# Raw multi-engine kernel for the profile adapter and expert MLP: hi/lo fp32r matmuls, staged weight pieces and a software pipeline over 16 token blocks

A Trainium2 kernel in raw Bass, reviewed for correctness before it was run.

## The reference

~~~python
import numpy as np
import jax
import jax.numpy as jnp
def _softmax(x, axis=-1):
    return jax.nn.softmax(x, axis=axis)
def _gelu(x):
    return jax.nn.gelu(x, approximate=True)
def _silu(x):
    return jax.nn.silu(x)
def _sigmoid(x):
    return jax.nn.sigmoid(x)
def _layernorm(x, axis=-1, eps=1e-05):
    m = jnp.mean(x, axis=axis, keepdims=True)
    v = jnp.var(x, axis=axis, keepdims=True)
    return (x - m) / jnp.sqrt(v + eps)
def _scatter_add(tgt, idx, src, axis=0):
    return tgt.at[idx].add(src)
def _segment_sum(src, seg, n):
    return jax.ops.segment_sum(src, seg, n)
kernel_name = 'mk_cond_resid_d2_seqx_r2_9675d6'
def setup_inputs(seed: int=0):
    np.random.seed(seed)
    _w = jnp.asarray
    def _rec_inputs():
        import jax
        import jax.numpy as jnp
        _rk = jax.random.key(seed)
        x = 7.971e-05 + 1 * jax.random.normal(jax.random.fold_in(_rk, 1), (8, 1024, 512), jnp.float32)
        _lenS = 1024 - jax.random.randint(jax.random.fold_in(_rk, 7), (8,), 0, max(1, 1024 // 4) + 1, jnp.int32)
        _lenS2 = 1024 - jax.random.randint(jax.random.fold_in(_rk, 8), (8,), 0, max(1, 1024 // 4) + 1, jnp.int32)
        itok_B_0_6 = jax.random.randint(jax.random.fold_in(_rk, 11), (8,), 0, 7, jnp.int32)
        itok_B_0_15 = jax.random.randint(jax.random.fold_in(_rk, 12), (8,), 0, 16, jnp.int32)
        return (x, itok_B_0_6, itok_B_0_15)
    x, itok_B_0_6, itok_B_0_15 = _rec_inputs()
    def _L0_cond_setup():
        import jax, jax.numpy as jnp
        import numpy as np
        N_PROFILES = 8
        HIDDEN = 512
        BOTTLENECK = 128
        EPS = 1e-05
        key = jax.random.key(seed)
        ks = jax.random.split(key, 8)
        B, S, H, K, P = (16, 1024, HIDDEN, BOTTLENECK, N_PROFILES)
        down_w = jax.random.normal(ks[0], (P, H, K), dtype=jnp.float32) * (1.0 / np.sqrt(H))
        down_b = jax.random.normal(ks[1], (P, K), dtype=jnp.float32) * 0.01
        up_w = jax.random.normal(ks[2], (P, K, H), dtype=jnp.float32) * (1.0 / np.sqrt(K))
        up_b = jax.random.normal(ks[3], (P, H), dtype=jnp.float32) * 0.01
        ln_g = jnp.ones((P, H), dtype=jnp.float32)
        ln_b = jnp.zeros((P, H), dtype=jnp.float32)
        hidden = jax.random.normal(ks[4], (B, S, H), dtype=jnp.float32)
        profile_ids = jax.random.randint(ks[5], (B,), 0, P)
        return {'hidden': hidden, 'profile_ids': profile_ids, 'down_w': down_w, 'down_b': down_b, 'up_w': up_w, 'up_b': up_b, 'ln_g': ln_g, 'ln_b': ln_b}
    _L0_cond_all = _L0_cond_setup()
    _L0_cond_in = {k: v for k, v in _L0_cond_all.items() if k in ('down_w', 'down_b', 'up_w', 'up_b', 'ln_g', 'ln_b')}
    del _L0_cond_all
    def _L1_cond_setup():
        import jax, jax.numpy as jnp
        import numpy as np
        B, N, DIM = (32, 512, 512)
        HID = 2048
        PART = 128
        OUT = 512
        SHARED = OUT - PART
        E = 16
        key = jax.random.key(seed)
        ks = jax.random.split(key, 8)
        s = 0.02
        return {'x': jax.random.normal(ks[0], (B, N, DIM), dtype=jnp.float32), 'indices': jax.random.randint(ks[1], (B,), 0, E, dtype=jnp.int64), 'fc1_w': jax.random.normal(ks[2], (HID, DIM), dtype=jnp.float32) * s, 'fc1_b': jnp.zeros((HID,), dtype=jnp.float32), 'fc2_w': jax.random.normal(ks[3], (SHARED, HID), dtype=jnp.float32) * s, 'fc2_b': jnp.zeros((SHARED,), dtype=jnp.float32), 'experts_w': jax.random.normal(ks[4], (E, PART, HID), dtype=jnp.float32) * s, 'experts_b': jnp.zeros((E, PART), dtype=jnp.float32)}
    _L1_cond_all = _L1_cond_setup()
    _L1_cond_in = {k: v for k, v in _L1_cond_all.items() if k in ('fc1_w', 'fc1_b', 'fc2_w', 'fc2_b', 'experts_w', 'experts_b')}
    del _L1_cond_all
    return {'x': x, 'itok_B_0_6': itok_B_0_6, 'itok_B_0_15': itok_B_0_15, 'L0_cond_down_w': _L0_cond_in['down_w'], 'L0_cond_down_b': _L0_cond_in['down_b'], 'L0_cond_up_w': _L0_cond_in['up_w'], 'L0_cond_up_b': _L0_cond_in['up_b'], 'L0_cond_ln_g': _L0_cond_in['ln_g'], 'L0_cond_ln_b': _L0_cond_in['ln_b'], 'L1_cond_fc1_w': _L1_cond_in['fc1_w'], 'L1_cond_fc1_b': _L1_cond_in['fc1_b'], 'L1_cond_fc2_w': _L1_cond_in['fc2_w'], 'L1_cond_fc2_b': _L1_cond_in['fc2_b'], 'L1_cond_experts_w': _L1_cond_in['experts_w'], 'L1_cond_experts_b': _L1_cond_in['experts_b']}
def reference(x, itok_B_0_6, itok_B_0_15, L0_cond_down_w, L0_cond_down_b, L0_cond_up_w, L0_cond_up_b, L0_cond_ln_g, L0_cond_ln_b, L1_cond_fc1_w, L1_cond_fc1_b, L1_cond_fc2_w, L1_cond_fc2_b, L1_cond_experts_w, L1_cond_experts_b):
    import jax
    import jax.numpy as jnp
    def _L0_cond_ref(hidden, profile_ids, down_w, down_b, up_w, up_b, ln_g, ln_b):
        import jax, jax.numpy as jnp
        import numpy as np
        N_PROFILES = 8
        HIDDEN = 512
        BOTTLENECK = 128
        EPS = 1e-05
        Wd = down_w[profile_ids]
        bd = down_b[profile_ids][:, None]
        Wu = up_w[profile_ids]
        bu = up_b[profile_ids][:, None]
        g = ln_g[profile_ids][:, None]
        b = ln_b[profile_ids][:, None]
        z = jax.nn.relu(jnp.einsum('bsh,bhk->bsk', hidden, Wd) + bd)
        y = hidden + jnp.einsum('bsk,bkh->bsh', z, Wu) + bu
        mu = jnp.mean(y, axis=-1, keepdims=True)
        var = jnp.mean(jnp.square(y - mu), axis=-1, keepdims=True)
        return (y - mu) * jax.lax.rsqrt(var + EPS) * g + b
    def _L1_cond_ref(x, indices, fc1_w, fc1_b, fc2_w, fc2_b, experts_w, experts_b):
        import jax, jax.numpy as jnp
        import numpy as np
        B, N, DIM = (32, 512, 512)
        HID = 2048
        PART = 128
        OUT = 512
        SHARED = OUT - PART
        E = 16
        h = jax.nn.gelu(jnp.einsum('bnd,hd->bnh', x, fc1_w) + fc1_b, approximate=False)
        shared = jnp.einsum('bnh,sh->bns', h, fc2_w) + fc2_b
        We = experts_w[indices]
        be = experts_b[indices]
        expert_x = jnp.einsum('bnh,bph->bnp', h, We) + be[:, None, :]
        return jnp.concatenate([shared, expert_x], axis=-1)
    x = x + _L0_cond_ref(x, itok_B_0_6, L0_cond_down_w, L0_cond_down_b, L0_cond_up_w, L0_cond_up_b, L0_cond_ln_g, L0_cond_ln_b)
    x = x + _L1_cond_ref(x, itok_B_0_15, L1_cond_fc1_w, L1_cond_fc1_b, L1_cond_fc2_w, L1_cond_fc2_b, L1_cond_experts_w, L1_cond_experts_b)
    return x
_drawn_inputs = setup_inputs
def setup_inputs(seed=0):
    import zlib
    import numpy as np
    out = dict(_drawn_inputs(seed))
    spreads = {'L0_cond_ln_g': (1.0, 0.2),
     'L0_cond_ln_b': (0.0, 0.1),
     'L1_cond_fc1_b': (0.0, 0.271),
     'L1_cond_fc2_b': (0.0, 0.1),
     'L1_cond_experts_b': (0.0, 0.339)}
    factors = {'L0_cond_down_b': 8.0, 'L0_cond_up_b': 8.0}
    for name, (base, spread) in spreads.items():
        noise = np.random.default_rng([zlib.crc32(name.encode()), seed]).standard_normal(out[name].shape)
        drawn = base * np.exp(spread * noise) if base else spread * noise
        out[name] = jnp.asarray(drawn.astype(out[name].dtype))
    for name, factor in factors.items():
        out[name] = (out[name] * factor).astype(out[name].dtype)
    return out
~~~

## The kernel

A first version; none has passed the check yet.

The kernel fuses a profile-selected bottleneck adapter with layer norm and a 2048-wide GELU MLP whose last 128 output channels come from a per-sequence expert. Each fp32 operand is split into an fp32r high and low part, and three matmuls recover near-fp32 products. The work runs in 512-token blocks: while the MLP of one block runs, the adapter of the next is interleaved at fixed steps. Weights stay in SBUF, and they enter through six staging slots that ScalarE (high part) and GpSimd (low part) drain under running semaphore counts.

~~~python
import concourse.bass as bass
from concourse import mybir
from contextlib import ExitStack
P = 128
BATCH, SEQ, D = 8, 1024, 512
NPROF, NEXP = 8, 16
HID, SHARED = 2048, 384
TB = 512
NBLK = BATCH * SEQ // TB
PER_SEQ = SEQ // TB
C = D // P
T = TB // P
J = HID // P
LAG = 2
PIECE = 512
STAGES = 6
W1_PIECES = HID * D // P // PIECE
W2_PIECES = HID * SHARED // P // PIECE
EXP_PIECES = HID * (D - SHARED) // P // PIECE
JQ = J // EXP_PIECES
EPS = 1e-5
XSPLIT_AT = {3: (0, 1), 5: (2,), 6: (3,)}
DOWN_AT = {4: (0,), 5: (1,), 6: (2,), 7: (3,)}
Z_AT = 8
UP_AT = {9: (0, 1), 10: (2, 3)}
Y_AT = {10: (0, 1), 11: (2, 3)}
RSTD_AT = 11
NORM_AT = 12
TRANSPOSE_AT = {13: (0, 1), 14: (2, 3)}
X1_AT = {14: (0, 1), 15: (2, 3)}
PROFILE_AT = 13
EXPERT_AT = {6: 0, 10: 1, 14: 2}
def _first_pieces():
    order = {-1: [("down", 0), ("up", 0), ("w1", 0), ("w1", 1)]}
    sent = 0
    for j in range(J):
        order[j] = [("w1", j + 2)] if j + 2 < J else []
        if j % JQ == 0:
            order[j].append(("exp", j // JQ))
        while sent * PIECE < (j + 1) * SHARED:
            order[j].append(("w2", sent))
            sent += 1
    return order
FIRST_PIECES = _first_pieces()
FIRST_INDEX = {}
for _step in range(-1, J):
    for _item in FIRST_PIECES[_step]:
        FIRST_INDEX[_item] = len(FIRST_INDEX)
N_FIRST = len(FIRST_INDEX)
NEXT_ORDER = [("down", 0), ("up", 0), ("exp", 0), ("exp", 1), ("exp", 2), ("exp", 3)]
def build(nc, x, x_t, itok_prof, itok_exp, down_w, up_w, prof_vecs, up_b, w1, w2, exp_w,
          exp_b, const_vecs, out_t):
    fp32, fp32r = mybir.dt.float32, mybir.dt.float32r
    ALU, ACT = mybir.AluOpType, mybir.ActivationFunctionType
    ctx = ExitStack()
    with ctx:
        def sb(name, shape, dt=fp32):
            return ctx.enter_context(nc.sbuf_tensor(name, shape, dt))
        def sem(name):
            return ctx.enter_context(nc.semaphore(name))
        w1_s = sb("w1_s", [P, 2, J * C * P], fp32r)
        w2_s = sb("w2_s", [P, 2, J * SHARED], fp32r)
        exp_s = sb("exp_s", [P, 2, J * P], fp32r)
        down_s = sb("down_s", [P, 2, C * P], fp32r)
        up_s = sb("up_s", [P, 2, D], fp32r)
        stage = sb("stage", [P, STAGES, PIECE])
        x_rows = sb("x_rows", [P, T, D])
        x_cols = sb("x_cols", [P, PER_SEQ, C, TB])
        xs = sb("xs", [P, 2, 2, TB], fp32r)
        x1_s = sb("x1_s", [P, 2, C, TB], fp32r)
        z_raw = sb("z_raw", [P, TB])
        h_raw = sb("h_raw", [P, 2, TB])
        h_s = sb("h_s", [P, 3, 2, TB], fp32r)
        prof_v = sb("prof_v", [P, 1 + 2 * C])
        bup = sb("bup", [P, D])
        const_v = sb("const_v", [P, J + SHARED // P])
        exp_v = sb("exp_v", [P, 1])
        ident = sb("ident", [P, P])
        stats = sb("stats", [P, T, 6])
        mean_var = sb("mean_var", [P, T, 2])
        var_eps = sb("var_eps", [P, T])
        rstd = sb("rstd", [P, T])
        neg_half = sb("neg_half", [P, T])
        acc = [ctx.enter_context(nc.psum_tensor(f"acc{o}", [P, TB], fp32)) for o in range(C)]
        hid = [ctx.enter_context(nc.psum_tensor(f"hid{k}", [P, TB], fp32)) for k in range(2)]
        bank_a = ctx.enter_context(nc.psum_tensor("bank_a", [P, TB], fp32))
        bank_b = ctx.enter_context(nc.psum_tensor("bank_b", [P, TB], fp32))
        UP_BANK = [bank_b, bank_a, bank_b, bank_a]
        TR_BANK = [bank_b, bank_a, bank_b, bank_a]
        x_loaded, const_loaded = sem("x_loaded"), sem("const_loaded")
        xt_loaded = [sem(f"xt_loaded{c}") for c in range(C)]
        prof_loaded, exp_v_loaded = sem("prof_loaded"), sem("exp_v_loaded")
        stage_loaded = [sem(f"stage_loaded{s}") for s in range(STAGES)]
        out_stored = [sem(f"out_stored{o}") for o in range(C)]
        stage_hi, stage_split = sem("stage_hi"), sem("stage_split")
        ident_zero, ident_ready = sem("ident_zero"), sem("ident_ready")
        xb_ready, x_hi, x_split, xtb_ready = sem("xb_ready"), sem("x_hi"), sem("x_split"), sem("xtb_ready")
        down_done, z_done, z_hi, z_split = sem("down_done"), sem("z_done"), sem("z_hi"), sem("z_split")
        up_done, y_done, stats_done, aggr_done = sem("up_done"), sem("y_done"), sem("stats_done"), sem("aggr_done")
        var_done, rstd_done, norm_done, tr_done = sem("var_done"), sem("rstd_done"), sem("norm_done"), sem("tr_done")
        x1_done, x1_hi, x1_split = sem("x1_done"), sem("x1_hi"), sem("x1_split")
        fc1_done, gelu_done, h_hi, h_split = sem("fc1_done"), sem("gelu_done"), sem("h_hi"), sem("h_split")
        fc2_done, acc_done, out_ready = sem("fc2_done"), sem("acc_done"), sem("out_ready")
        block = ctx.enter_context(nc.Block())
        def wait(eng, s, value):
            if not isinstance(value, int) or value > 0:
                eng.wait_ge(s, value)
        def plain(ap):
            return ap.bitcast(fp32)
        def piece_dst(kind, n, half):
            tensor = {"w1": w1_s, "w2": w2_s, "exp": exp_s, "down": down_s, "up": up_s}[kind]
            return tensor[:, half, n * PIECE:(n + 1) * PIECE]
        def next_index(m, v, seq0):
            return N_FIRST + len(NEXT_ORDER) * (seq0 - 1) + m + (len(NEXT_ORDER) * v if not isinstance(v, int) or v else 0)
        def stage_slot(m, seq0):
            return (N_FIRST + len(NEXT_ORDER) * (seq0 - 1) + m) % STAGES
        assert len(NEXT_ORDER) == STAGES
        def stage_uses(m, v, seq0):
            return (N_FIRST + len(NEXT_ORDER) * (seq0 - 1) + m) // STAGES + 1 + v
        def counter(v, seq0, q):
            def count(per, n, shift=0):
                fixed = per * (PER_SEQ * seq0 + q + shift) + n
                return fixed + v * (per * PER_SEQ) if not isinstance(v, int) else fixed
            return count
        @block.sync
        def _(sp):
            def load_piece(kind, n, slot, uses, src):
                sp.dma_start(stage[:, slot, :], src).then_inc(stage_loaded[slot], 16)
            def source(kind, n, prof=None, expert=None):
                if kind == "w1":
                    return w1[:, n * PIECE:(n + 1) * PIECE]
                if kind == "w2":
                    return w2[:, n * PIECE:(n + 1) * PIECE]
                if kind == "exp":
                    return exp_w[bass.ds(expert, 1), :, n * PIECE:(n + 1) * PIECE].rearrange("e p n -> (e p) n")
                w = down_w if kind == "down" else up_w
                return w[bass.ds(prof, 1), :, :].rearrange("e p n -> (e p) n")
            def load_first(item):
                k = FIRST_INDEX[item]
                wait(sp, stage_split, k + 1 - STAGES)
                load_piece(*item, k % STAGES, 0, source(*item, prof0, expert0))
            def load_next(m, v, seq0, prof, expert):
                wait(sp, stage_split, next_index(m, v, seq0) + 1 - STAGES)
                load_piece(*NEXT_ORDER[m], stage_slot(m, seq0), 0, source(*NEXT_ORDER[m], prof, expert))
            def load_profile(prof):
                sp.dma_start(prof_v[:], prof_vecs[bass.ds(prof, 1), :, :].rearrange("e p n -> (e p) n")).then_inc(prof_loaded, 16)
                sp.dma_start(bup[:], up_b[bass.ds(prof, 1), :].to_broadcast([P, D])).then_inc(prof_loaded, 16)
            def chosen(itok, n, most):
                return sp.value_load(itok[0:1, bass.ds(n, 1)], min_val=0, max_val=most)
            def block_rows(blk):
                return x[bass.ds(blk, 1), :, :].rearrange("b p n -> (b p) n").rearrange("p (t d) -> p t d", t=T)
            def block_cols(tensor, blk, c):
                return tensor[bass.ds(blk, 1), :, c, :].rearrange("b p n -> (b p) n")
            prof0 = chosen(itok_prof, 0, NPROF - 1)
            for c in range(C):
                sp.dma_start(x_cols[:, 0, c, :], block_cols(x_t, 0, c)).then_inc(xt_loaded[c], 16)
                if c == 0:
                    load_piece("down", 0, 0, 0, source("down", 0, prof0))
            load_piece("up", 0, 1, 0, source("up", 0, prof0))
            load_profile(prof0)
            sp.dma_start(x_rows[:], block_rows(0)).then_inc(x_loaded, 16)
            expert0 = chosen(itok_exp, 0, NEXP - 1)
            for item in FIRST_PIECES[-1][2:]:
                load_first(item)
            sp.dma_start(const_v[:], const_vecs).then_inc(const_loaded, 16)
            sp.dma_start(exp_v[:], exp_b[bass.ds(expert0, 1), :, :].rearrange("e p n -> (e p) n")).then_inc(exp_v_loaded, 16)
            def one_block(v, seq0, q, first, last, ids):
                count = counter(v, seq0, q)
                start = first and q == 0
                more = not (last and q == PER_SEQ - 1)
                blk = PER_SEQ * (seq0 + v) + q
                if q == 0:
                    ids["expert"] = chosen(itok_exp, seq0 + v, NEXP - 1) if not first else expert0
                    if not last:
                        ids["next_prof"] = chosen(itok_prof, seq0 + 1 + v, NPROF - 1)
                        ids["next_expert"] = chosen(itok_exp, seq0 + 1 + v, NEXP - 1)
                if more:
                    sp.wait_ge(tr_done, count(C, 0, 1))
                    sp.dma_start(x_rows[:], block_rows(blk + 1)).then_inc(x_loaded, 16)
                if not start:
                    for o in range(C):
                        sp.wait_ge(out_ready, count(C, o + 1, -1))
                        sp.dma_start(block_cols(out_t, blk - 1, o), x_cols[:, (q + 1) % 2, o, :]).then_inc(out_stored[o], 16)
                if more:
                    for c in range(C):
                        if not start:
                            sp.wait_ge(out_stored[c], count(16, 0))
                        sp.dma_start(x_cols[:, (q + 1) % 2, c, :], block_cols(x_t, blk + 1, c)).then_inc(xt_loaded[c], 16)
                if q == 0 and not first:
                    sp.dma_start(exp_v[:], exp_b[bass.ds(ids["expert"], 1), :, :].rearrange("e p n -> (e p) n")).then_inc(exp_v_loaded, 16)
                if start:
                    for j in range(J):
                        for item in FIRST_PIECES[j]:
                            load_first(item)
                if not last:
                    for m in (range(5) if q == 0 else (5,)):
                        load_next(m, v, seq0 + 1, ids["next_prof"], ids["next_expert"])
                    if q == 0:
                        sp.wait_ge(x1_done, count(C, 0, 2))
                        load_profile(ids["next_prof"])
            def sequence(v, seq0, first=False, last=False):
                ids = {}
                for q in range(PER_SEQ):
                    one_block(v, seq0, q, first, last, ids)
            sequence(0, 0, first=True)
            with sp.Fori(0, BATCH - 2) as v:
                sequence(v, 1)
            sequence(0, BATCH - 1, last=True)
            for o in range(C):
                sp.wait_ge(out_ready, C * (NBLK - 1) + o + 1)
                sp.dma_start(block_cols(out_t, NBLK - 1, o), x_cols[:, (NBLK - 1) % 2, o, :]).then_inc(out_stored[o], 16)
            for o in range(C):
                sp.wait_ge(out_stored[o], 16 * NBLK)
        @block.tensor
        def _(pe):
            def three(out, w_hi, w_lo, m_hi, m_lo, start, stop):
                nc.tensor.matmul(out, w_hi, m_hi, start=start, stop=False)
                nc.tensor.matmul(out, w_hi, m_lo, start=False, stop=False)
                return nc.tensor.matmul(out, w_lo, m_hi, start=False, stop=stop)
            def down(count, shift, c, weights):
                if c == 0:
                    wait(pe, x1_done, count(C, 0, shift))
                    if weights is not None:
                        pe.wait_ge(stage_split, weights)
                pe.wait_ge(x_split, count(C, c + 1, shift))
                k = slice(c * P, (c + 1) * P)
                three(bank_a[:], down_s[:, 0, k], down_s[:, 1, k], xs[:, c % 2, 0, :], xs[:, c % 2, 1, :],
                      c == 0, c == C - 1).then_inc(down_done, 1)
            def up(count, shift, t, weights):
                if t == 0:
                    pe.wait_ge(z_split, count(1, 1, shift))
                    if weights is not None:
                        pe.wait_ge(stage_split, weights)
                if t >= 2:
                    pe.wait_ge(y_done, count(T, t - 1, shift))
                k = slice(t * P, (t + 1) * P)
                three(UP_BANK[t][:], xs[:, 0, 0, k], xs[:, 0, 1, k], up_s[:, 0, :], up_s[:, 1, :],
                      True, True).then_inc(up_done, 1)
            def transpose(count, shift, c):
                if c == 0:
                    pe.wait_ge(norm_done, count(T, T, shift))
                if c >= 2:
                    pe.wait_ge(x1_done, count(C, c - 1, shift))
                for t in range(T):
                    ins = nc.tensor.transpose(TR_BANK[c][:, t * P:(t + 1) * P],
                                              x_rows[:, t, c * P:(c + 1) * P], ident[:])
                ins.then_inc(tr_done, 1)
            def fc1(count, j, start_block):
                wait(pe, gelu_done, count(J, j - 1))
                if start_block:
                    pe.wait_ge(stage_split, FIRST_INDEX[("w1", j)] + 1)
                for c in range(C):
                    if j == 0:
                        pe.wait_ge(x1_split, count(C, c + 1))
                    k = slice((j * C + c) * P, (j * C + c + 1) * P)
                    ins = three(hid[j % 2][:], w1_s[:, 0, k], w1_s[:, 1, k], x1_s[:, 0, c, :], x1_s[:, 1, c, :],
                                c == 0, c == C - 1)
                ins.then_inc(fc1_done, 1)
            def fc2(count, j, start_block, weights):
                pe.wait_ge(h_split, count(J, j + 1))
                if start_block:
                    last = (("w2", ((j + 1) * SHARED - 1) // PIECE), ("exp", j // JQ))
                    pe.wait_ge(stage_split, max(FIRST_INDEX[i] for i in last) + 1)
                elif weights is not None and j % JQ == 0:
                    pe.wait_ge(stage_split, weights[j // JQ])
                for o in range(C):
                    if j == 0:
                        wait(pe, out_ready, count(C, o + 1, -1))
                    if o < SHARED // P:
                        k = slice(j * SHARED + o * P, j * SHARED + (o + 1) * P)
                        w_hi, w_lo = w2_s[:, 0, k], w2_s[:, 1, k]
                    else:
                        k = slice(j * P, (j + 1) * P)
                        w_hi, w_lo = exp_s[:, 0, k], exp_s[:, 1, k]
                    ins = three(acc[o][:], w_hi, w_lo, h_s[:, j % 3, 0, :], h_s[:, j % 3, 1, :], j == 0, j == J - 1)
                    if j == J - 1:
                        ins.then_inc(acc_done, 1)
                if j < J - 1:
                    ins.then_inc(fc2_done, 1)
            zero = counter(0, 0, 0)
            for c in range(C):
                down(zero, 0, c, FIRST_INDEX[("down", 0)] + 1)
            for t in range(T):
                up(zero, 0, t, FIRST_INDEX[("up", 0)] + 1)
            pe.wait_ge(ident_ready, 1)
            for c in range(C):
                transpose(zero, 0, c)
            def sequence(v, seq0, first=False, last=False):
                for q in range(PER_SEQ):
                    count = counter(v, seq0, q)
                    start_block = first and q == 0
                    more = not (last and q == PER_SEQ - 1)
                    new_profile = more and q == PER_SEQ - 1
                    down_w_at = next_index(0, v, seq0 + 1) + 1 if new_profile else None
                    up_w_at = next_index(1, v, seq0 + 1) + 1 if new_profile else None
                    exp_at = [next_index(2 + n, v, seq0) + 1 for n in range(EXP_PIECES)] if q == 0 and not first else None
                    for j in range(J):
                        fc1(count, j, start_block)
                        if j >= LAG:
                            fc2(count, j - LAG, start_block, exp_at)
                        if more:
                            for c in DOWN_AT.get(j, ()):
                                down(count, 1, c, down_w_at)
                            for t in UP_AT.get(j, ()):
                                up(count, 1, t, up_w_at)
                            for c in TRANSPOSE_AT.get(j, ()):
                                transpose(count, 1, c)
                    for j in range(J - LAG, J):
                        fc2(count, j, start_block, exp_at)
            sequence(0, 0, first=True)
            with pe.Fori(0, BATCH - 2) as v:
                sequence(v, 1)
            sequence(0, BATCH - 1, last=True)
        @block.scalar
        def _(act):
            def piece_hi(kind, n, slot, uses):
                act.wait_ge(stage_loaded[slot], uses * 16)
                nc.scalar.activation(piece_dst(kind, n, 0), stage[:, slot, :], ACT.Copy).then_inc(stage_hi, 1)
            def first_hi(item):
                k = FIRST_INDEX[item]
                piece_hi(*item, k % STAGES, k // STAGES + 1)
            def next_hi(m, v, seq0):
                piece_hi(*NEXT_ORDER[m], stage_slot(m, seq0), stage_uses(m, v, seq0))
            def split_x(count, shift, q, c):
                act.wait_ge(xt_loaded[c], count(16, 16, shift))
                if c == 0:
                    wait(act, up_done, count(T, 0, shift))
                elif c == 1:
                    wait(act, down_done, count(C, 0, shift))
                else:
                    act.wait_ge(down_done, count(C, c - 1, shift))
                nc.scalar.activation(xs[:, c % 2, 0, :], x_cols[:, q, c, :], ACT.Copy).then_inc(x_hi, 1)
            def relu_z(count, shift):
                act.wait_ge(down_done, count(C, C, shift))
                wait(act, z_split, count(1, 0, shift))
                nc.scalar.activation(z_raw[:], bank_a[:], ACT.Relu, bias=prof_v[:, 0:1]).then_inc(z_done, 1)
            def split_x1(count, shift, q):
                for c in range(C):
                    act.wait_ge(x1_done, count(C, c + 1, shift))
                    nc.scalar.activation(x1_s[:, 0, c, :], x_cols[:, q, c, :], ACT.Copy).then_inc(x1_hi, 1)
            zero = counter(0, 0, 0)
            first_hi(("down", 0))
            for c in range(C):
                split_x(zero, 0, 0, c)
            first_hi(("up", 0))
            act.wait_ge(prof_loaded, 32)
            relu_z(zero, 0)
            for item in FIRST_PIECES[-1][2:]:
                first_hi(item)
            act.wait_ge(const_loaded, 16)
            split_x1(zero, 0, 0)
            def sequence(v, seq0, first=False, last=False):
                for q in range(PER_SEQ):
                    count = counter(v, seq0, q)
                    more = not (last and q == PER_SEQ - 1)
                    for j in range(J):
                        act.wait_ge(fc1_done, count(J, j + 1))
                        wait(act, h_split, count(J, j - 1))
                        nc.scalar.activation(h_raw[:, j % 2, :], hid[j % 2][:], ACT.Gelu,
                                             bias=const_v[:, j:j + 1]).then_inc(gelu_done, 1)
                        if first and q == 0:
                            for item in FIRST_PIECES[j]:
                                first_hi(item)
                        if j == 0 and q == 0 and not first:
                            act.wait_ge(acc_done, count(C, 0))
                            next_hi(5, v, seq0)
                        if not more:
                            continue
                        for c in XSPLIT_AT.get(j, ()):
                            split_x(count, 1, (q + 1) % 2, c)
                        if j == Z_AT:
                            if q == PER_SEQ - 1:
                                act.wait_ge(prof_loaded, 32 * (seq0 + 2) + (32 * v if not isinstance(v, int) else 0))
                            relu_z(count, 1)
                        if q == 0 and not last and j == PROFILE_AT:
                            act.wait_ge(down_done, count(C, 0, 2))
                            next_hi(0, v, seq0 + 1)
                            act.wait_ge(up_done, count(T, 0, 2))
                            next_hi(1, v, seq0 + 1)
                        if q == PER_SEQ - 1 and j in EXPERT_AT:
                            n = EXPERT_AT[j]
                            act.wait_ge(fc2_done, count(J - 1, (n + 1) * JQ))
                            next_hi(2 + n, v, seq0 + 1)
                    if more:
                        split_x1(count, 1, (q + 1) % 2)
            sequence(0, 0, first=True)
            with act.Fori(0, BATCH - 2) as v:
                sequence(v, 1)
            sequence(0, BATCH - 1, last=True)
        @block.vector
        def _(dve):
            def split_x(count, shift, q, c):
                dve.wait_ge(x_hi, count(C, c + 1, shift))
                nc.vector.tensor_tensor(xs[:, c % 2, 1, :], x_cols[:, q, c, :], plain(xs[:, c % 2, 0, :]),
                                        ALU.subtract).then_inc(x_split, 1)
            def split_z(count, shift):
                dve.wait_ge(z_done, count(1, 1, shift))
                nc.vector.tensor_copy(xs[:, 0, 0, :], z_raw[:]).then_inc(z_hi, 1)
                dve.wait_ge(z_hi, count(1, 1, shift))
                nc.vector.tensor_tensor(xs[:, 0, 1, :], z_raw[:], plain(xs[:, 0, 0, :]),
                                        ALU.subtract).then_inc(z_split, 1)
            def residual_stats(count, shift, t):
                if t == 0:
                    dve.wait_ge(xb_ready, count(1, 1, shift))
                dve.wait_ge(up_done, count(T, t + 1, shift))
                nc.vector.tensor_tensor(x_rows[:, t, :], UP_BANK[t][:], x_rows[:, t, :], ALU.add).then_inc(y_done, 1)
                dve.wait_ge(y_done, count(T, t + 1, shift))
                nc.vector.bn_stats(stats[:, t, :], x_rows[:, t, :]).then_inc(stats_done, 1)
                dve.wait_ge(stats_done, count(T, t + 1, shift))
                nc.vector.bn_aggr(mean_var[:, t, :], stats[:, t, :]).then_inc(aggr_done, 1)
            def norm(count, shift):
                dve.wait_ge(rstd_done, count(1, 1, shift))
                for t in range(T):
                    nc.vector.tensor_scalar(x_rows[:, t, :], x_rows[:, t, :], mean_var[:, t, 0:1], rstd[:, t:t + 1],
                                            ALU.subtract, ALU.mult).then_inc(norm_done, 1)
            def make_x1(count, shift, q, c):
                dve.wait_ge(tr_done, count(C, c + 1, shift))
                dve.wait_ge(xtb_ready, count(C, c + 1, shift))
                nc.vector.scalar_tensor_tensor(out=x_cols[:, q, c, :], in0=TR_BANK[c][:], scalar=prof_v[:, 1 + c:2 + c],
                                               in1=x_cols[:, q, c, :], op0=ALU.mult, op1=ALU.add).then_inc(x1_done, 1)
            def split_x1(count, shift, q):
                for c in range(C):
                    dve.wait_ge(x1_hi, count(C, c + 1, shift))
                    nc.vector.tensor_tensor(x1_s[:, 1, c, :], x_cols[:, q, c, :], plain(x1_s[:, 0, c, :]),
                                            ALU.subtract).then_inc(x1_split, 1)
            zero = counter(0, 0, 0)
            for c in range(C):
                split_x(zero, 0, 0, c)
            split_z(zero, 0)
            for t in range(T):
                residual_stats(zero, 0, t)
            norm(zero, 0)
            for c in range(C):
                make_x1(zero, 0, 0, c)
            split_x1(zero, 0, 0)
            dve.wait_ge(const_loaded, 16)
            def sequence(v, seq0, first=False, last=False):
                for q in range(PER_SEQ):
                    count = counter(v, seq0, q)
                    more = not (last and q == PER_SEQ - 1)
                    for j in range(J):
                        dve.wait_ge(gelu_done, count(J, j + 1))
                        if j >= 3:
                            dve.wait_ge(fc2_done, count(J - 1, j - 2))
                        hi, lo = h_s[:, j % 3, 0, :], h_s[:, j % 3, 1, :]
                        nc.vector.tensor_copy(hi, h_raw[:, j % 2, :]).then_inc(h_hi, 1)
                        dve.wait_ge(h_hi, count(J, j + 1))
                        nc.vector.tensor_tensor(lo, h_raw[:, j % 2, :], plain(hi), ALU.subtract).then_inc(h_split, 1)
                        if not more:
                            continue
                        for c in XSPLIT_AT.get(j, ()):
                            split_x(count, 1, (q + 1) % 2, c)
                        if j == Z_AT:
                            split_z(count, 1)
                        for t in Y_AT.get(j, ()):
                            residual_stats(count, 1, t)
                        if j == NORM_AT:
                            norm(count, 1)
                        for c in X1_AT.get(j, ()):
                            make_x1(count, 1, (q + 1) % 2, c)
                    if more:
                        split_x1(count, 1, (q + 1) % 2)
                    if q == 0:
                        dve.wait_ge(exp_v_loaded, 16 * (seq0 + 1) + (16 * v if not isinstance(v, int) else 0))
                    for o in range(C):
                        bias = const_v[:, J + o:J + o + 1] if o < SHARED // P else exp_v[:]
                        dve.wait_ge(acc_done, count(C, o + 1))
                        nc.vector.scalar_tensor_tensor(out=x_cols[:, q, o, :], in0=acc[o][:], scalar=bias,
                                                       in1=x_cols[:, q, o, :], op0=ALU.add, op1=ALU.add).then_inc(out_ready, 1)
            sequence(0, 0, first=True)
            with dve.Fori(0, BATCH - 2) as v:
                sequence(v, 1)
            sequence(0, BATCH - 1, last=True)
        @block.gpsimd
        def _(pool):
            def piece_lo(kind, n, slot, index):
                pool.wait_ge(stage_hi, index + 1)
                nc.gpsimd.tensor_tensor(piece_dst(kind, n, 1), stage[:, slot, :], plain(piece_dst(kind, n, 0)),
                                        ALU.subtract).then_inc(stage_split, 1)
            def first_lo(item):
                k = FIRST_INDEX[item]
                piece_lo(*item, k % STAGES, k)
            def next_lo(m, v, seq0):
                piece_lo(*NEXT_ORDER[m], stage_slot(m, seq0), next_index(m, v, seq0))
            def add_up_bias(count, shift):
                pool.wait_ge(x_loaded, count(16, 16, shift))
                nc.gpsimd.tensor_tensor(x_rows[:], x_rows[:], bup[:].unsqueeze(1).to_broadcast([P, T, D]),
                                        ALU.add).then_inc(xb_ready, 1)
            def add_norm_bias(count, shift, q, c):
                pool.wait_ge(x_split, count(C, c + 1, shift))
                nc.gpsimd.tensor_scalar(x_cols[:, q, c, :], x_cols[:, q, c, :], prof_v[:, 1 + C + c:2 + C + c], None,
                                        ALU.add).then_inc(xtb_ready, 1)
            def make_rstd(count, shift):
                pool.wait_ge(aggr_done, count(T, T, shift))
                wait(pool, norm_done, count(T, 0, shift))
                nc.gpsimd.tensor_scalar(var_eps[:], mean_var[:, :, 1], EPS, None, ALU.add).then_inc(var_done, 1)
                pool.wait_ge(var_done, count(1, 1, shift))
                nc.gpsimd.tensor_tensor(rstd[:], var_eps[:], neg_half[:], ALU.pow).then_inc(rstd_done, 1)
            first_lo(("down", 0))
            nc.gpsimd.memset(neg_half[:], -0.5)
            nc.gpsimd.memset(ident[:], 0.0).then_inc(ident_zero, 1)
            pool.wait_ge(ident_zero, 1)
            nc.gpsimd.affine_select(out=ident[:], in_=ident[:], compare_op=ALU.not_equal, fill=1.0, base=0,
                                    pattern=[[-1, P]], channel_multiplier=1).then_inc(ident_ready, 1)
            first_lo(("up", 0))
            zero = counter(0, 0, 0)
            pool.wait_ge(prof_loaded, 32)
            add_up_bias(zero, 0)
            for c in range(C):
                add_norm_bias(zero, 0, 0, c)
            make_rstd(zero, 0)
            for item in FIRST_PIECES[-1][2:]:
                first_lo(item)
            def sequence(v, seq0, first=False, last=False):
                for q in range(PER_SEQ):
                    count = counter(v, seq0, q)
                    more = not (last and q == PER_SEQ - 1)
                    if q == 0 and not first:
                        next_lo(5, v, seq0)
                    for j in range(J):
                        if first and q == 0:
                            for item in FIRST_PIECES[j]:
                                first_lo(item)
                        if not more:
                            continue
                        if j == 2:
                            if q == PER_SEQ - 1:
                                pool.wait_ge(prof_loaded, 32 * (seq0 + 2) + (32 * v if not isinstance(v, int) else 0))
                            add_up_bias(count, 1)
                        for c in XSPLIT_AT.get(j, ()):
                            add_norm_bias(count, 1, (q + 1) % 2, c)
                        if j == RSTD_AT:
                            make_rstd(count, 1)
                        if q == 0 and not last and j == PROFILE_AT:
                            next_lo(0, v, seq0 + 1)
                            next_lo(1, v, seq0 + 1)
                        if q == PER_SEQ - 1 and j in EXPERT_AT:
                            next_lo(2 + EXPERT_AT[j], v, seq0 + 1)
            sequence(0, 0, first=True)
            with pool.Fori(0, BATCH - 2) as v:
                sequence(v, 1)
            sequence(0, BATCH - 1, last=True)
def kernel(x, itok_B_0_6, itok_B_0_15, L0_cond_down_w, L0_cond_down_b, L0_cond_up_w, L0_cond_up_b,
           L0_cond_ln_g, L0_cond_ln_b, L1_cond_fc1_w, L1_cond_fc1_b, L1_cond_fc2_w, L1_cond_fc2_b,
           L1_cond_experts_w, L1_cond_experts_b):
    import numpy as np
    import concourse.bacc as bacc
    from concourse import mybir as mb
    from concourse.bass_utils import run_bass_kernel_spmd
    a = {n: np.asarray(t) for n, t in dict(
        x=x, prof=itok_B_0_6, exp=itok_B_0_15, dw=L0_cond_down_w, db=L0_cond_down_b, uw=L0_cond_up_w,
        ub=L0_cond_up_b, g=L0_cond_ln_g, b=L0_cond_ln_b, w1=L1_cond_fc1_w, b1=L1_cond_fc1_b,
        w2=L1_cond_fc2_w, b2=L1_cond_fc2_b, we=L1_cond_experts_w, be=L1_cond_experts_b).items()}
    rows = a["x"].reshape(NBLK, P, T * D)
    cols = a["x"].reshape(NBLK, P, T, C, P).transpose(0, 4, 3, 2, 1).reshape(NBLK, P, C, TB)
    ins = {
        "x_rows_d": rows,
        "x_cols_d": cols,
        "itok_prof_d": a["prof"].reshape(1, BATCH),
        "itok_exp_d": a["exp"].reshape(1, BATCH),
        "down_w_d": a["dw"].reshape(NPROF, C, P, P).transpose(0, 2, 1, 3).reshape(NPROF, P, C * P),
        "up_w_d": a["uw"],
        "prof_vecs_d": np.concatenate([a["db"].reshape(NPROF, P, 1), a["g"].reshape(NPROF, C, P).transpose(0, 2, 1),
                                       a["b"].reshape(NPROF, C, P).transpose(0, 2, 1)], axis=2),
        "up_b_d": a["ub"],
        "w1_d": a["w1"].reshape(J, P, C, P).transpose(3, 0, 2, 1).reshape(P, J * C * P),
        "w2_d": a["w2"].reshape(SHARED, J, P).transpose(2, 1, 0).reshape(P, J * SHARED),
        "exp_w_d": a["we"].reshape(NEXP, P, J, P).transpose(0, 3, 2, 1).reshape(NEXP, P, J * P),
        "exp_b_d": a["be"].reshape(NEXP, P, 1),
        "const_vecs_d": np.concatenate([a["b1"].reshape(J, P).transpose(1, 0),
                                        a["b2"].reshape(SHARED // P, P).transpose(1, 0)], axis=1),
    }
    ins = {n: np.ascontiguousarray(t) for n, t in ins.items()}
    nc = bacc.Bacc("TRN2", target_bir_lowering=False, num_devices=1, dynamic_dma_scratch_size=1024)
    args = [nc.dram_tensor(n, t.shape, mb.dt.from_np(t.dtype), kind="ExternalInput").ap() for n, t in ins.items()]
    out = nc.dram_tensor("out_d", (NBLK, P, C, TB), mb.dt.float32, kind="ExternalOutput").ap()
    build(nc, *args, out)
    r = run_bass_kernel_spmd(nc, [ins], core_ids=[0])
    got = r.results[0]["out_d"]
    return got.reshape(NBLK, P, C, T, P).transpose(0, 4, 3, 2, 1).reshape(BATCH, SEQ, D)
~~~

## The check

The check is the build for the chip, then a run in the instruction-level simulator with its race detector on. The run must end, and the outputs must be finite and agree with the reference within bounds. The ways it can end:

A. it passes
B. a data race: two accesses to the same memory (SBUF, PSUM or DRAM) that nothing orders, a PSUM bank conflict among them
C. a semaphore race: a wait that different increments can meet, or an increment or clear that is not ordered with a wait and can change what the wait sees
D. deadlock or hang: instructions wait on each other for ever, whether the build finds the cycle, the simulator stops, or the run times out
E. NaN or inf turns up in an output or on the way
F. wrong values: finite, but they differ from the reference by more than the check allows
G. a read of memory that was never written or still holds another tile's data, or an access out of bounds
H. the build refuses the kernel: no space, an operand or instruction that the hardware rules do not allow, or a check of the builder such as low-precision accumulation
I. the chip stops the program with an error

## The review, before the run

**Staging ring (most risk).** SP fills `stage`, ACT writes the high half and increments `stage_hi`, and Pool writes the low half and increments `stage_split`. Every consumer waits for "piece index + 1". That is sound only if ACT and Pool handle pieces in index order.

`_first_pieces` gives `w1` 15 and `w2` 10 at step 13 (indices 31 and 32). At step 14, `11*512 = 5632 < 15*384 = 5760`, so `("w2", 11)` becomes index 33. `N_FIRST` is 34, so the next sequence's down and up pieces are 34 and 35.

Those two are handled at `j == PROFILE_AT`, which is 13, with `q == 0 and not last`; the first sequence is included. In block 0 both ACT and Pool therefore run 31, 32, 34, 35, 33.

- Pool `next_lo(0)` waits `stage_hi >= 35`, met by ACT's pieces 34 and 35. It makes `stage_split` 34.
- Pool `next_lo(1)` waits for 36, met by ACT's step-14 piece. It makes `stage_split` 35.
- Pool `first_lo(("w2", 11))` comes last and makes it 36.

Nothing hangs, because ACT's step 14 does not need Pool's piece 35.

PE `fc2(14)` reads `w2_s` columns 5376 to 5759, so it needs piece 11. It waits `max(FIRST_INDEX[...]) + 1 = 34`, which piece 34 already satisfies. Its other wait, `h_split`, goes back to gelu 14, and ACT issues piece 33's high write after that gelu. So neither the ACT write nor the Pool write of `w2` piece 11 is ordered before this read. `fc2(15)` orders the high half through gelu 15, but not the low half.

In time the writes probably land first, since `fc1(15)` and `fc2(13)` stand between. Values may then be right, but no semaphore orders the pair.

The same slip reaches SP: piece 39 goes to slot 3 and waits `stage_split >= 34`, which does not cover Pool's read of piece 33 in that slot. Later groups run in order (5, 0, 1, 2, 3, 4). The waits for the new down and up weights (35 and 36) do cover pieces 34 and 35.

**Other buffers, found ordered**
- `h_s` has three slots: `fc2_done` for j >= 3, and `acc_done` across blocks.
- `h_raw`: `h_split` of j-2. `hid`: `gelu_done` of j-2.
- `xs`: `up_done` or `down_done` before each overwrite; `split_z` follows all four downs.
- `x1_s` is rewritten only after `fc1_done` 16.
- `x_rows` reloads after `tr_done`; `x_cols` reloads after `out_stored`.
- `prof_v` and `bup` reload after `x1_done` of both blocks; `exp_v` reloads after `out_ready` of the previous block.
- Two DMAs share `prof_loaded`, but every wait asks for the full multiple of 32.

**PSUM.** Four `acc`, two `hid`, `bank_a` and `bank_b` make eight banks. Up 2 and 3 wait `y_done`, transposes 2 and 3 wait `x1_done`, and the next down waits for all of `x1_done`. `acc` restarts after `out_ready`. As the Trainium skill's PSUM page says, engines must be kept apart by bank and quadrant; these waits do that.

**Deadlock.** Down, z, up, stats, rstd, norm and transpose each wait only on an earlier step or on work already issued in the same step. At step 10, up 2 waits for DVE step 10, which of PE's step-10 work needs only `fc1(10)`.

**Space and layout.** SBUF comes to about 222,000 bytes per partition of 229,376, with scratch cut to 1 KiB: tight, but it fits. The token order p*T+t agrees between rows, columns and output, and the weight reshapes match the `lhsT` use.

**Numerics.** The three-term split and biased variance are right. Gelu, Relu and Copy should share a table set. Pool `pow` and fp32r outputs are small build risks.

**Least trust:** `fc2`'s start-block wait on `stage_split` for `("w2", 11)`.

A 0.08, B 0.72, C 0.04, D 0.02, E 0.01, F 0.02, G 0.03, H 0.07, I 0.01

Forecast: B

## The result

The version failed with a data race.

~~~text
RaceCondition: Single-core race (core 0)
READ(w2_s) without proper synchronization with prior op WRITE(w2_s) which is Activation instruction #65, but this READ is only synchronized with Activation instructions through #64.
Prior Instruction I-3754 : ACT Activation wait:S[stage_loaded3]>=96 out=[dt.float32r@w2_s_set+5632:[[12288, 128], [1, 512]]] in=[dt.float32@stage_set+1536:[[3072, 128], [1, 512]], 0, 1, 0] func=ActivationFunctionType.Copy  update:S[stage_hi]++1
Current Instruction I-1112 :  PE Matmult out=[dt.float32@acc2_set:[[512, 128], [1, 512]]] in=[dt.float32r@h_s_set+2048:[[3072, 128], [1, 512]], dt.float32r@w2_s_set+5632:[[12288, 128], [1, 128]]] start_tensor_calc=False stop_tensor_calc=False tile_size=(128, 128) tile_position=(0, 0) 
~~~

## The repair

A later version passed the same check. Against the failing version:

~~~diff
--- before.py
+++ after.py
@@ -28,7 +28,7 @@
 NORM_AT = 12
 TRANSPOSE_AT = {13: (0, 1), 14: (2, 3)}
 X1_AT = {14: (0, 1), 15: (2, 3)}
-PROFILE_AT = 13
+PROFILE_AT = J - 1
 EXPERT_AT = {6: 0, 10: 1, 14: 2}
 def _first_pieces():
     order = {-1: [("down", 0), ("up", 0), ("w1", 0), ("w1", 1)]}
@@ -81,6 +81,7 @@
         var_eps = sb("var_eps", [P, T])
         rstd = sb("rstd", [P, T])
         neg_half = sb("neg_half", [P, T])
+        eps = sb("eps", [P, T])
         acc = [ctx.enter_context(nc.psum_tensor(f"acc{o}", [P, TB], fp32)) for o in range(C)]
         hid = [ctx.enter_context(nc.psum_tensor(f"hid{k}", [P, TB], fp32)) for k in range(2)]
         bank_a = ctx.enter_context(nc.psum_tensor("bank_a", [P, TB], fp32))
@@ -93,10 +94,11 @@
         stage_loaded = [sem(f"stage_loaded{s}") for s in range(STAGES)]
         out_stored = [sem(f"out_stored{o}") for o in range(C)]
         stage_hi, stage_split = sem("stage_hi"), sem("stage_split")
-        ident_zero, ident_ready = sem("ident_zero"), sem("ident_ready")
+        const_set, ident_ready = sem("const_set"), sem("ident_ready")
         xb_ready, x_hi, x_split, xtb_ready = sem("xb_ready"), sem("x_hi"), sem("x_split"), sem("xtb_ready")
         down_done, z_done, z_hi, z_split = sem("down_done"), sem("z_done"), sem("z_hi"), sem("z_split")
         up_done, y_done, stats_done, aggr_done = sem("up_done"), sem("y_done"), sem("stats_done"), sem("aggr_done")
+        stats_seen = sem("stats_seen")
         var_done, rstd_done, norm_done, tr_done = sem("var_done"), sem("rstd_done"), sem("norm_done"), sem("tr_done")
         x1_done, x1_hi, x1_split = sem("x1_done"), sem("x1_hi"), sem("x1_split")
         fc1_done, gelu_done, h_hi, h_split = sem("fc1_done"), sem("gelu_done"), sem("h_hi"), sem("h_split")
@@ -407,6 +409,7 @@
                 dve.wait_ge(y_done, count(T, t + 1, shift))
                 nc.vector.bn_stats(stats[:, t, :], x_rows[:, t, :]).then_inc(stats_done, 1)
                 dve.wait_ge(stats_done, count(T, t + 1, shift))
+                dve.sem_inc(stats_seen)
                 nc.vector.bn_aggr(mean_var[:, t, :], stats[:, t, :]).then_inc(aggr_done, 1)
             def norm(count, shift):
                 dve.wait_ge(rstd_done, count(1, 1, shift))
@@ -488,18 +491,20 @@
                                         ALU.add).then_inc(xb_ready, 1)
             def add_norm_bias(count, shift, q, c):
                 pool.wait_ge(x_split, count(C, c + 1, shift))
-                nc.gpsimd.tensor_scalar(x_cols[:, q, c, :], x_cols[:, q, c, :], prof_v[:, 1 + C + c:2 + C + c], None,
+                nc.gpsimd.tensor_tensor(x_cols[:, q, c, :], x_cols[:, q, c, :],
+                                        prof_v[:, 1 + C + c:2 + C + c].to_broadcast([P, TB]),
                                         ALU.add).then_inc(xtb_ready, 1)
             def make_rstd(count, shift):
                 pool.wait_ge(aggr_done, count(T, T, shift))
                 wait(pool, norm_done, count(T, 0, shift))
-                nc.gpsimd.tensor_scalar(var_eps[:], mean_var[:, :, 1], EPS, None, ALU.add).then_inc(var_done, 1)
+                nc.gpsimd.tensor_tensor(var_eps[:], mean_var[:, :, 1], eps[:], ALU.add).then_inc(var_done, 1)
                 pool.wait_ge(var_done, count(1, 1, shift))
                 nc.gpsimd.tensor_tensor(rstd[:], var_eps[:], neg_half[:], ALU.pow).then_inc(rstd_done, 1)
             first_lo(("down", 0))
-            nc.gpsimd.memset(neg_half[:], -0.5)
-            nc.gpsimd.memset(ident[:], 0.0).then_inc(ident_zero, 1)
-            pool.wait_ge(ident_zero, 1)
+            nc.gpsimd.memset(neg_half[:], -0.5).then_inc(const_set, 1)
+            nc.gpsimd.memset(eps[:], EPS).then_inc(const_set, 1)
+            nc.gpsimd.memset(ident[:], 0.0).then_inc(const_set, 1)
+            pool.wait_ge(const_set, 3)
             nc.gpsimd.affine_select(out=ident[:], in_=ident[:], compare_op=ALU.not_equal, fill=1.0, base=0,
                                     pattern=[[-1, P]], channel_multiplier=1).then_inc(ident_ready, 1)
             first_lo(("up", 0))
~~~

## Which parts matter

Each of these was run through the same check:

- only the part of the repair at lines 31 to 31 (from `PROFILE_AT = 13`) of the failing version: passed the check
- only the part of the repair at lines 84 to 84 (from `acc = [ctx.enter_context(nc.psum_tensor(f"acc{o}", [P, TB], fp32)) for`) of the failing version: failed with a data race, as before
- only the part of the repair at lines 491 to 491 (from `nc.gpsimd.tensor_scalar(x_cols[:, q, c, :], x_cols[:, q, c, :], prof_v`) of the failing version: failed with a data race, as before

## Why

**The fault.** Pieces 34 and 35 are handled before piece 33 in the first block, but every `stage_split` wait assumes index order. `_first_pieces` places `("w1", 15)` and `("w2", 10)` at step 13, indices 31 and 32, and `("w2", 11)` at step 14, index 33. `N_FIRST` is 34. With `PROFILE_AT = 13`, `next_hi` and `next_lo` for the next sequence's down and up pieces (34, 35) run at step 13 under `q == 0 and not last`. The first sequence meets that condition, so ACT and Pool both take 31, 32, 34, 35, 33.

**The reader.** The tool's matmul writes `acc2` and reads `w2_s` at 5632. Since 14*384 + 2*128 = 5632, it belongs to `fc2(14)` with o = 2. `h_s` at 2048 is slot 2, and 14 % 3 = 2. Its guard is `max(FIRST_INDEX[i] for i in last) + 1` = 34. Only Pool increments `stage_split`, in program order, so the 34th increment always belongs to piece 34, never to piece 33.

**The writer.** The output at 5632 is 11*512, `w2` piece 11. Its stage offset 1536 is slot 33 % 6 = 3, and its wait is (33 // 6 + 1)*16 = 96.

**The numbers 64 and 65.** ACT issues 13 activations before block 0 and is at 58 after step 12. At step 13 come gelu 59, pieces 60 and 61, then down 62 and up 63. At step 14 gelu is 64 and piece 33 is 65.

PE's `stage_split` wait reaches ACT through 63, because `next_lo(0)` waits `stage_hi >= 35`. Its `h_split` wait reaches gelu 14, which is 64. Nothing reaches 65.

By the code, Pool's low half of piece 33 is equally unordered with the third matmul of the group. SP's piece 39 has the wait for `stage_split` 34 as its guard on slot 3, which does not cover Pool's read of piece 33. The report names neither.

**The repair.** `PROFILE_AT = J - 1` moves 34 and 35 to step 15, after piece 33. The 34th `stage_split` increment is then Pool's low half of piece 33. That write waits for `stage_hi` 34, which is ACT's high half of the same piece. This is a cure: the unchanged waits now mean what they count. Run alone, this line passed.

The `eps` declaration alone and the `add_norm_bias` change alone still failed as before. The remaining lines (`const_set`, `stats_seen`, the `make_rstd` change) have no run of their own, but line 31 passed without them, so curing this race does not need them.

**Not settled.** The runs do not show why those other lines were added, whether the late write ever lost in time, or what the later step costs in speed.

## On a chip

The hazard is real: the code has no semaphore path from either write of piece 11 to the reads of `fc2(14)`. The Trainium skill's architecture page calls unsynchronised concurrent access to the same memory a real hazard between independent engines. If the write came late, the matmuls of `fc2(14)` with o = 2, and those of `fc2(15)` as far as the low half goes, would use whatever `w2_s` held and could give wrong sums in block 0; no run shows whether the timing on a chip allows that.

## The review in hindsight

The review was right in both cause and letter. The deciding step was listing the piece order of the first sequence as "31, 32, 34, 35, 33" and setting it against the guard of `fc2(14)`: "It waits `max(FIRST_INDEX[...]) + 1 = 34`, which piece 34 already satisfies." It then tested the other route, `h_split`, and saw that it ends at gelu 14, just before the high write. The tool prints the same boundary as #64 and #65.

It could have been sharper in one place. It named columns 5376 to 5759 as the read of `fc2(14)`, but piece 10 ends at 5631, so of that read only the o = 2 slice from 5632 on is exposed. That is the slice in the report. Its remark that the writes "probably land first" rests on no timing shown; it rightly did not let that outweigh the missing order.

## What to carry to other kernels

When one running count stands for "piece k is ready", write out the order in which the incrementing engine really handles the pieces and compare it with the index order, above all where a start-up schedule meets the steady one. A wait for k + 1 proves only that k + 1 increments happened, not which pieces made them. Then check whether any other wait of the reader reaches the writer's instruction, since a path that stops one instruction short does not order that write.
